# A change to a kernel

A Trainium2 kernel in Tile. Each change is traced through the code before it is run; then its result is given, and at the end why.

## The inputs

From the reference program:

~~~python
kernel_name = 'mk_xattn_ffn_d1_seqx_r8_18c863'
~~~

The reference program's inputs, by name, type and shape:

~~~text
x: float32 [8, 128, 512]
ctx_4096: float32 [8, 128, 512]
mask_1x1xSxS2_bk0: bool [1, 1, 128, 128]
L0_xattn_Wq: float32 [512, 4096]
L0_xattn_Wk: float32 [512, 1024]
L0_xattn_Wv: float32 [512, 1024]
L0_xattn_Wo: float32 [4096, 512]
L0_ffn_w1: float32 [1376, 512]
L0_ffn_w2: float32 [1376, 512]
L0_ffn_w3: float32 [512, 1376]
~~~

## The kernel

This version passes the check below.

~~~python
import math
from contextlib import ExitStack
import numpy as np
import concourse.bass as bass
import concourse.tile as tile
from concourse import mybir
from concourse.masks import make_identity
from concourse._compat import with_exitstack
F32 = mybir.dt.float32
F32R = mybir.dt.float32r
BF16 = mybir.dt.bfloat16
I32 = mybir.dt.int32
U8 = mybir.dt.uint8
AF = mybir.ActivationFunctionType
ALU = mybir.AluOpType
AX = mybir.AxisListType
P = 128
B, T, D = 8, 128, 512
NH, NKV, HD = 32, 8, 128
G = NH // NKV
H = 1376
KT = D // P
NHT = (H + P - 1) // P
EPS = 1e-5
ATTN_MULT = 0.08838834764831845
CAP = 30.0
BLK = 64
NF4 = np.array(
    [-1.0, -0.6961928009986877, -0.5250730514526367, -0.39491748809814453,
     -0.28444138169288635, -0.18477343022823334, -0.09105003625154495, 0.0,
     0.07958029955625534, 0.16093020141124725, 0.24611230194568634,
     0.33791524171829224, 0.44070982933044434, 0.5626170039176941,
     0.7229568362236023, 1.0], dtype=np.float32)
BOUNDS = (NF4[:-1] + NF4[1:]) * np.float32(0.5)
BIG = 2.0 ** 100
NEG = [i for i in range(15) if NF4[i] < 0]
POS = [i for i in range(15) if NF4[i + 1] > 0]
def tables():
    e = np.arange(0, HD, 2, dtype=np.float32)
    inv = (np.float32(1.0) / np.float32(10000.0) ** (e / np.float32(HD))).astype(np.float32)
    phase = np.arange(T, dtype=np.float32)[:, None] * inv[None, :]
    phase = np.tile(phase, (1, 2)).T
    cos, sin = np.cos(phase).astype(np.float32), np.sin(phase).astype(np.float32)
    sgn = sin.copy()
    sgn[:HD // 2] *= -1
    bias = np.array([np.nextafter(BOUNDS[i], np.float32(np.inf)) if i in NEG else -BOUNDS[i]
                     for i in range(15)] + [0], dtype=np.float32) * np.float32(BIG)
    return (np.ascontiguousarray(np.stack([cos, sgn])),
            np.ascontiguousarray(np.broadcast_to(bias, (P, 16))))
@with_exitstack
def block_kernel(ctx: ExitStack, tc: tile.TileContext, x, ctxt, mask, wq, wk, wv, wo, w1, w2, w3,
                 rope_tab, nf_bias, out):
    nc = tc.nc
    V, S, Q, E = nc.vector, nc.scalar, nc.gpsimd, nc.tensor
    cp = ctx.enter_context(tc.tile_pool(name="const", bufs=1))
    dram = ctx.enter_context(tc.tile_pool(name="dram", bufs=1, space=bass.MemoryType.DRAM))
    ps = ctx.enter_context(tc.tile_pool(name="ps", bufs=2, space=bass.MemoryType.PSUM))
    tp = ctx.enter_context(tc.tile_pool(name="tp", bufs=2))
    nf = ctx.enter_context(tc.tile_pool(name="nf", bufs=2))
    def bank(tag, name):
        return ps.tile([P, 512], F32, tag=tag, name=name, bufs=2 if tag in ("q", "tr") else 1)
    w12t_d = dram.tile([NHT, 2, P, 2, KT, P], F32, name="w12t_d")
    kr_d = dram.tile([NKV, 2, P, 512], F32, name="kr_d")
    v_d = dram.tile([NKV, P, B, HD], F32, name="v_d")
    dq3_d = dram.tile([P, 4 * H], F32, name="dq3_d")
    ident = cp.tile([P, P], F32, name="ident")
    make_identity(nc, ident)
    tab = cp.tile([P, 2, T], F32, name="tab")
    bias = cp.tile([P, 16], F32, name="bias")
    acc = [cp.tile([P, D], F32, name=f"acc{b}") for b in range(B)]
    def rsqrt(v, y, n, name):
        i = tp.tile([P, n], I32, tag="rs_i", name=f"i_{name}")
        t = tp.tile([P, n], F32, tag="rs_t", name=f"t_{name}")
        V.tensor_single_scalar(i, v.bitcast(I32), 1, op=ALU.logical_shift_right)
        V.tensor_scalar(y.bitcast(I32), i, -1.0, float(0x5F3759DF), ALU.mult, ALU.add)
        for _ in range(4):
            V.tensor_tensor(t, y, y, ALU.mult)
            V.scalar_tensor_tensor(t, t, -0.5, v, ALU.mult, ALU.mult)
            V.scalar_tensor_tensor(y, t, 1.5, y, ALU.add, ALU.mult)
    class LayerNorm:
        def __init__(self, bs, name):
            self.bs, self.name = list(bs), name
            n = len(self.bs)
            self.mv = tp.tile([P, n, 2], F32, tag="ln_mv", name=f"mv_{name}")
            self.y = tp.tile([P, n], F32, tag="ln_y", name=f"y_{name}")
            v = tp.tile([P, n], F32, tag="ln_v", name=f"v_{name}")
            for i, b in enumerate(self.bs):
                st = tp.tile([P, 6], F32, tag="ln_st", name=f"st_{name}_{b}")
                V.bn_stats(st, acc[b])
                V.bn_aggr(self.mv[:, i], st)
            V.tensor_single_scalar(v, self.mv[:, :, 1], EPS, op=ALU.add)
            rsqrt(v, self.y, n, name)
        def rows(self, b):
            i = self.bs.index(b)
            xn = tp.tile([P, D], F32, tag="t2", name=f"xn_{self.name}_{b}")
            V.tensor_scalar(xn, acc[b], self.mv[:, i, 0:1], self.y[:, i:i + 1], ALU.subtract, ALU.mult)
            return xn
    def split(hi, lo, src, engine):
        S.copy(hi, src)
        engine.tensor_tensor(lo, src, hi, ALU.subtract)
    def transposed(hi, lo, src, name, tag="tr"):
        pt = bank(tag, f"pt_{name}")
        for k in range(KT):
            E.transpose(pt[:, k * P:(k + 1) * P], src[:, k * P:(k + 1) * P], ident)
        split(hi, lo, pt.rearrange("p (k t) -> p k t", k=KT), V)
    def product(out, pairs):
        n = len(pairs)
        for i, ((ah, al), (bh, bl)) in enumerate(pairs):
            E.matmul(out, ah, bl, start=i == 0, stop=False)
            E.matmul(out, ah, bh, start=False, stop=False)
            E.matmul(out, al, bh, start=False, stop=i == n - 1)
    class Unit:
        def __init__(self, i):
            self.i, self.h, self.u = i, i if i < NHT else None, i - NHT
            self.n = 1024 if i < NHT else min(1024, 4 * H - self.u * 1024)
            self.nb = self.n // BLK
        def load(self):
            w = self.w = nf.tile([P, 1024], F32, tag="nf_w", name=f"w_{self.i}", bufs=3)[:, :self.n]
            if self.h is None:
                lo = self.u * 1024
                nc.sync.dma_start(w, w3.rearrange("(p e) h -> p (e h)", e=4)[:, lo:lo + self.n])
                return
            rows = slice(self.h * P, min(H, self.h * P + P))
            n = rows.stop - rows.start
            if n < P:
                Q.memset(w, 0.0)
            for j, src in enumerate((w1, w2)):
                nc.sync.dma_start(w[:n, j * D:(j + 1) * D], src[rows])
        def blocks(self, ap):
            return ap.rearrange("p (b k) -> p b k", k=BLK)
        def each(self, ap):
            return ap.unsqueeze(2).to_broadcast([P, self.nb, BLK])
        def scale(self):
            self.a = nf.tile([P, 16], F32, tag="nf_a", name=f"na_{self.i}")[:, :self.nb]
            r = self.r = nf.tile([P, 16], F32, tag="nf_r", name=f"nr_{self.i}")[:, :self.nb]
            V.tensor_reduce(self.a, self.blocks(self.w), AX.X, ALU.max, apply_absolute_value=True)
            V.tensor_single_scalar(r, self.a, 2.0 ** -126, op=ALU.max)
            V.reciprocal(r, r)
        def normalize(self):
            w = self.blocks(self.w)
            Q.tensor_tensor(w, w, self.each(self.r), ALU.mult)
        def bound(self, i):
            m = nf.tile([P, 1024], BF16, tag="nf_m", name=f"nm_{self.i}_{i}", bufs=3)[:, :self.n]
            up = i in POS
            S.activation(m, self.w, AF.Relu, bias=bias[:, i:i + 1], scale=BIG if up else -BIG)
            step = float(NF4[i + 1] - NF4[i])
            if i == NEG[-1]:
                self.c = nf.tile([P, 1024], F32, tag="nf_c", name=f"nc_{self.i}")[:, :self.n]
                V.tensor_single_scalar(self.c, m, step, op=ALU.min)
            else:
                V.scalar_tensor_tensor(self.c, m, step, self.c, ALU.min,
                                       ALU.subtract if i == POS[0] else ALU.add)
        def finish(self):
            Q.tensor_tensor(self.blocks(self.w), self.blocks(self.c), self.each(self.a), ALU.mult)
        def store(self, j, pool):
            if self.h is None:
                if j == 0:
                    lo = self.u * 1024
                    nc.sync.dma_start(dq3_d[:, lo:lo + self.n], self.w)
                return
            t = pool.tile([P, 2, KT, P], F32R, tag="nf_t", name=f"dqt_{self.h}_{j}")
            transposed(t[:, 0], t[:, 1], self.w[:, j * D:(j + 1) * D], f"h{self.h}_{j}")
            nc.sync.dma_start(w12t_d[self.h, j], t.bitcast(F32))
    units = [Unit(i) for i in range(NHT + 6)]
    def quantize(ids, pool):
        for i in ids:
            u = units[i]
            for k, b in enumerate(NEG[::-1] + POS):
                u.bound(b)
                if k in (5, 8) and i > 0 and i != ids[0]:
                    units[i - 1].store(k // 8, pool)
                if k == 9 and i + 2 < len(units):
                    units[i + 2].load()
                if i + 1 < len(units):
                    if k == 10:
                        units[i + 1].scale()
                    if k == 11:
                        units[i + 1].normalize()
                yield
            u.finish()
        yield
        for j in range(2):
            u.store(j, pool)
            yield
    def pump(stream, n):
        for _ in range(n):
            if next(stream, stream) is stream:
                return
    with ExitStack() as c1:
        a1 = c1.enter_context(tc.tile_pool(name="a1", bufs=1))
        wp = c1.enter_context(tc.tile_pool(name="wp", bufs=2))
        stream = quantize(range(NHT + 2), wp)
        xT = [a1.tile([P, KT, B * T], F32R, name=f"xT_{i}") for i in range(2)]
        cosq = a1.tile([P, T], F32, name="cosq")
        sgnq = a1.tile([P, T], F32, name="sgnq")
        mt = a1.tile([P, T], F32, name="mt")
        qr = {}
        def stage(src, shape, name):
            raw = wp.tile([P, 512], F32, tag="raw", name=f"raw_{name}", bufs=4)
            if len(shape) == 3:
                raw = raw.rearrange("p (k n) -> p k n", k=shape[1])
            nc.sync.dma_start(raw, src)
            return raw
        def columns(w, h, name):
            raw = stage(w[h], [P, KT, HD], name)
            t = wp.tile([P, 2, KT, HD], F32R, tag="wq", name=name, bufs=5)
            return t, lambda: split(t[:, 0], t[:, 1], raw, Q)
        def rope(dst, src, cos, sgn, name):
            hd = HD // 2
            every = lambda ap: ap.unsqueeze(1).to_broadcast([P, 4, T])
            src4 = src.rearrange("p (b t) -> p b t", t=T)
            c = tp.tile([P, 4, T], F32, tag="t1", name=f"rc_{name}")
            s = tp.tile([P, 4, T], F32, tag="t2", name=f"rs_{name}")
            S.copy(s[:hd], src4[hd:])
            S.copy(s[hd:], src4[:hd])
            V.tensor_tensor(c, src4, every(cos), ALU.mult)
            Q.tensor_tensor(s, s, every(sgn), ALU.mult)
            return lambda: V.tensor_tensor(dst, c, s, ALU.add)
        wqt, todo = {}, {}
        def load_q(kv, g):
            wqt[kv, g], todo["q", kv, g] = columns(wq, kv * G + g, f"wq_{kv}_{g}")
        def q_proj(u, g):
            kv, half = divmod(u, 2)
            if g == 0:
                qr[u] = a1.tile([P, 4, G, T], F32, tag="qr", name=f"qr_{u}", bufs=2)
            pq = bank("q", f"pq_{u}_{g}")
            w = wqt[kv, g]
            cols = slice(half * 512, half * 512 + 512)
            product(pq, [((w[:, 0, k], w[:, 1, k]), (xT[0][:, k, cols], xT[1][:, k, cols])) for k in range(KT)])
            return rope(qr[u][:, :, g, :], pq, cosq, sgnq, f"q{u}_{g}")
        with ExitStack() as c3:
            kv1 = c3.enter_context(tc.tile_pool(name="kv1", bufs=2))
            cT = [kv1.tile([P, KT, B * T], F32R, name=f"cT_{i}", bufs=1) for i in range(2)]
            wkt, wvt = {}, {}
            def load_c(half):
                cols = slice(half * 512, half * 512 + 512)
                for k in range(KT):
                    raw = stage(ctxt[k * P:(k + 1) * P, cols], [P, 512], f"c_{half}_{k}")
                    split(cT[0][:, k, cols], cT[1][:, k, cols], raw, V)
            def load_v(j):
                t = wvt[j] = kv1.tile([P, 2, KT, 512], F32R, tag="wv", name=f"wv_{j}", bufs=1)
                for k in range(KT):
                    raw = stage(wv[k * P:(k + 1) * P, j * 512:(j + 1) * 512], [P, 512], f"wv_{j}_{k}")
                    split(t[:, 0, k], t[:, 1, k], raw, Q)
            def k_proj(kv, half):
                cols = slice(half * 512, half * 512 + 512)
                pk = bank("q", f"pk_{kv}_{half}")
                w = wkt[kv]
                product(pk, [((w[:, 0, k], w[:, 1, k]), (cT[0][:, k, cols], cT[1][:, k, cols])) for k in range(KT)])
                kr = kv1.tile([P, 512], F32, tag="kr", name=f"kr_{kv}_{half}")
                rope(kr.rearrange("p (b t) -> p b t", t=T), pk, tab[:, 0], tab[:, 1], f"k{kv}_{half}")()
                nc.sync.dma_start(kr_d[kv, half], kr)
            def v_proj(j, b):
                own = slice(b * T, b * T + T)
                pv = bank("tr", f"pvp_{j}_{b}")
                w = wvt[j]
                product(pv, [((cT[0][:, k, own], cT[1][:, k, own]), (w[:, 0, k], w[:, 1, k])) for k in range(KT)])
                v = kv1.tile([P, 4, HD], F32, tag="v", name=f"v_{j}_{b}")
                S.copy(v, pv.rearrange("p (a d) -> p a d", a=4))
                nc.sync.dma_start(v_d[4 * j:4 * j + 4, :, b, :].rearrange("a p d -> p a d"), v)
            def load_k(kv):
                wkt[kv], later = columns(wk, kv, f"wk_{kv}")
                later()
            load_k(0)
            load_c(0)
            nc.sync.dma_start(tab, rope_tab.rearrange("c d t -> d c t"))
            load_c(1)
            units[0].load()
            nc.sync.dma_start(bias, nf_bias)
            load_v(0)
            units[1].load()
            load_k(1)
            mk8 = a1.tile([P, T], U8, name="mk8")
            nc.sync.dma_start(mk8, mask)
            for b in range(B):
                nc.sync.dma_start(acc[b], x[b])
            units[0].scale()
            units[0].normalize()
            vs = [[0, 1], [2, 3], [4, 5], [6, 7], [], [8, 9, 10], [11, 12, 13], [14, 15]]
            for kv in range(NKV):
                for half in range(2):
                    k_proj(kv, half)
                    pump(stream, 2)
                if 0 < kv and kv + 1 < NKV:
                    load_k(kv + 1)
                for n in vs[kv]:
                    v_proj(*divmod(n, B))
                    pump(stream, 1)
                if kv == 0:
                    mf = a1.tile([P, T], F32, name="mf")
                    V.tensor_copy(mf, mk8)
                    ones = a1.tile([P, P], F32, name="ones")
                    Q.memset(ones, 1.0)
                    pm = bank("s", "pm")
                    E.transpose(pm[:, :T], mf, ident)
                    V.tensor_copy(mt, pm[:, :T])
                    pa = bank("s", "pa")
                    E.matmul(pa[:, :T], ones, mt, start=True, stop=True)
                    some = a1.tile([P, T], F32, name="some")
                    V.tensor_single_scalar(some, pa[:, :T], 1.0, op=ALU.min)
                    V.tensor_tensor(cosq, tab[:, 0], some, ALU.mult)
                    V.tensor_tensor(sgnq, tab[:, 1], some, ALU.mult)
                    V.tensor_scalar(some, some, -1.0, 1.0, ALU.mult, ALU.add)
                    V.tensor_tensor(mt, mt, some, ALU.max)
                if kv == 1:
                    ln = LayerNorm(range(B), "x")
                if 2 <= kv < 6:
                    for b in (2 * kv - 4, 2 * kv - 3):
                        transposed(*(t[:, :, b * T:(b + 1) * T] for t in xT), ln.rows(b), f"x{b}", "s")
                if kv == 3:
                    load_v(1)
                if kv >= 5:
                    for g in ([0], [1], [2, 3])[kv - 5]:
                        load_q(0, g)
                        todo["q", 0, g]()
            for g in range(G):
                q_proj(0, g)()
                pump(stream, 1)
        at = c1.enter_context(tc.tile_pool(name="at", bufs=2))
        wot, krt, vt, em, aT, ad = {}, {}, {}, {}, {}, {}
        def load_o(kv, g):
            h = kv * G + g
            raw = stage(wo[h * HD:(h + 1) * HD], [P, D], f"wo_{kv}_{g}")
            t = wot[kv, g] = at.tile([P, 2, D], F32R, tag="wo", name=f"wo_{kv}_{g}", bufs=8)
            todo["o", kv, g] = lambda: split(t[:, 0], t[:, 1], raw, Q)
        def load_kv(kv):
            for half in range(2):
                krt[kv, half] = at.tile([P, 512], F32, tag="kr", name=f"krt_{kv}_{half}", bufs=4)
                nc.sync.dma_start(krt[kv, half], kr_d[kv, half])
            vt[kv] = at.tile([P, B, HD + 1], F32, tag="v", name=f"vt_{kv}")
            nc.sync.dma_start(vt[kv][:, :, :HD], v_d[kv])
            Q.memset(vt[kv][:, :, HD:], 1.0)
        def where(i):
            u, bb = divmod(i, 4)
            return u, u // 2, (u % 2) * 4 + bb, bb
        def scores(i):
            u, kv, b, bb = where(i)
            pl = bank("s", f"pl_{i}")
            E.matmul(pl, krt[kv, u % 2][:, bb * T:(bb + 1) * T], qr[u][:, bb].rearrange("p g t -> p (g t)"),
                     start=True, stop=True)
            th = at.tile([P, 512], F32, tag="th", name=f"th_{i}", bufs=3)
            S.activation(th, pl, AF.Tanh, scale=ATTN_MULT / CAP)
            S.activation(th, th, AF.Exp, scale=CAP)
            em[i] = th.rearrange("p (g t) -> p g t", g=G)
            Q.tensor_tensor(em[i], em[i], mt.unsqueeze(1).to_broadcast([P, G, T]), ALU.mult)
        def values(i):
            u, kv, b, bb = where(i)
            ad[i] = at.tile([P, G, HD], F32, tag="ad", name=f"ad_{i}")
            pv = ps.tile([P, G, 256], F32, tag="pv", name=f"pv_{i}", bufs=1)
            for g in range(G):
                E.matmul(pv[:, g, :HD + 1], em[i][:, g], vt[kv][:, b], start=True, stop=True)
            rs = tp.tile([P, G], F32, tag="rs", name=f"rs_{i}")
            V.reciprocal(rs.unsqueeze(2), pv[:, :, HD:HD + 1])
            V.tensor_tensor(ad[i], pv[:, :, :HD], rs.unsqueeze(2).to_broadcast([P, G, HD]), ALU.mult)
        def turn(i):
            aT[i] = at.tile([P, 2, G, T], F32R, tag="aT", name=f"aT_{i}")
            transposed(aT[i][:, 0], aT[i][:, 1], ad[i].rearrange("p g d -> p (g d)"), f"a{i}")
        def project(i):
            u, kv, b, bb = where(i)
            po = bank("wo", f"po_{i}")
            product(po, [((aT[i][:, 0, g], aT[i][:, 1, g]), (wot[kv, g][:, 0], wot[kv, g][:, 1]))
                         for g in range(G)])
            V.tensor_tensor(acc[b], acc[b], po, ALU.add)
        load_kv(0)
        for g in range(G):
            load_o(0, g)
            todo["o", 0, g]()
        N = 2 * NKV * 4
        for i in range(N + 3):
            u, kv, b, bb = where(i)
            s8 = i % 8
            more = i < N and kv + 1 < NKV
            if more:
                if s8 == 0:
                    load_kv(kv + 1)
                if s8 < 4:
                    load_q(kv + 1, s8)
                else:
                    load_o(kv + 1, s8 - 4)
            if 0 <= i - 3:
                project(i - 3)
            if 0 <= i - 2 < N:
                turn(i - 2)
            pump(stream, 1)
            added = q_proj(u + 1, bb) if i < N and u + 1 < 2 * NKV else None
            if 0 <= i - 1 < N:
                values(i - 1)
            if i < N:
                scores(i)
            if added:
                added()
            pump(stream, 1 + i % 2)
            if more:
                todo["q" if s8 < 4 else "o", kv + 1, s8 % 4]()
        pump(stream, 10 ** 6)
    f1 = ctx.enter_context(tc.tile_pool(name="f1", bufs=1))
    f2 = ctx.enter_context(tc.tile_pool(name="f2", bufs=2))
    stream = quantize(range(NHT + 2, len(units)), f2)
    hT = f1.tile([P, NHT, B * T], F32, name="hT")
    big = [2, KT, 512]
    def wide(name):
        return f1.tile([P] + big, F32R, tag="big", name=name, bufs=4)
    xT2 = [wide(f"xT2_{i}") for i in range(2)]
    for bs in (range(4), [4], [5], [6], [7]):
        ln = LayerNorm(bs, f"y{bs[0]}")
        for b in bs:
            o = (b % 4) * T
            transposed(*(xT2[b // 4][:, i, :, o:o + T] for i in range(2)), ln.rows(b), f"y{b}", "s")
    w12 = {}
    def gate_up(half, h):
        if h not in w12:
            w12[h] = f2.tile([P, 2, 2, KT, P], F32R, tag="w12", name=f"w12_{h}", bufs=3)
            nc.gpsimd.dma_start(w12[h], w12t_d[h].rearrange("j p i k n -> p j i k n"))
        w = w12[h]
        pg, pu = bank("q", f"pg_{half}_{h}"), bank("tr", f"pu_{half}_{h}")
        for j, p in enumerate((pg, pu)):
            product(p, [((w[:, j, 0, k], w[:, j, 1, k]), (xT2[half][:, 0, k], xT2[half][:, 1, k]))
                        for k in range(KT)])
        sg = tp.tile([P, 512], F32, tag="t1", name=f"sg_{half}_{h}")
        S.activation(sg, pg, AF.Silu)
        V.tensor_tensor(hT[:, h, half * 512:half * 512 + 512], sg, pu, ALU.mult)
    order = [(0, 0), (0, 1), (1, 0), (1, 1)] + [(half, h) for h in range(2, NHT) for half in range(2)]
    for half, h in order:
        gate_up(half, h)
        pump(stream, 3)
    pump(stream, 10 ** 6)
    w3t = [wide(f"w3t_{i}") for i in range((NHT + 3) // 4)]
    def turn_w3(h):
        n = min(P, H - h * P)
        pt = bank(("s", "wo")[h % 2], f"pt3_{h}")
        d3 = f2.tile([P, 4, P], F32, tag="d3", name=f"d3_{h}")[:, :, :n]
        nc.sync.dma_start(d3, dq3_d.rearrange("p (e h) -> p e h", e=4)[:, :, h * P:h * P + n])
        for e in range(4):
            E.transpose(pt[:n, e * P:(e + 1) * P], d3[:, e], ident)
        split(*(w3t[h // 4][:n, i, h % 4].rearrange("p (c e) -> p c e", e=4) for i in range(2)),
              pt[:n].rearrange("p (e c) -> p c e", e=4), V)
    for h in range(NHT):
        turn_w3(h)
    for b in range(B):
        pd = bank("q", f"pd_{b}")
        hs = f2.tile([P, 2, NHT, P], F32R, tag="w12", name=f"hs_{b}", bufs=3)
        split(hs[:, 0], hs[:, 1], hT[:, :, b * T:(b + 1) * T], V)
        pairs = []
        for h in range(NHT):
            n = min(P, H - h * P)
            t = w3t[h // 4]
            pairs.append(((hs[:n, 0, h], hs[:n, 1, h]), (t[:n, 0, h % 4], t[:n, 1, h % 4])))
        product(pd, pairs)
        o = f2.tile([P, D], F32, tag="o", name=f"o_{b}")
        V.tensor_tensor(o, acc[b], pd, ALU.add)
        nc.sync.dma_start(out[b], o)
_INS = ["x", "ctx_4096", "mask_1x1xSxS2_bk0", "L0_xattn_Wq", "L0_xattn_Wk", "L0_xattn_Wv",
        "L0_xattn_Wo", "L0_ffn_w1", "L0_ffn_w2", "L0_ffn_w3"]
def laid_out(name, a):
    if a.dtype == np.bool_:
        return a.reshape(a.shape[-2:])
    if name == "ctx_4096":
        return np.ascontiguousarray(a.reshape(B * T, D).T)
    if name in ("L0_xattn_Wq", "L0_xattn_Wk"):
        return np.ascontiguousarray(a.reshape(KT, P, -1, HD).transpose(2, 1, 0, 3))
    return a
def kernel(**inputs):
    import concourse.bacc as bacc
    from concourse.bass_utils import run_bass_kernel_spmd
    nc = bacc.Bacc("TRN2", target_bir_lowering=False, num_devices=1)
    arrays, args = {}, []
    for name in _INS:
        arrays[f"in_{name}"] = laid_out(name, np.ascontiguousarray(inputs[name]))
    arrays["in_rope"], arrays["in_bias"] = tables()
    for name, a in arrays.items():
        args.append(nc.dram_tensor(name, a.shape, mybir.dt.from_np(a.dtype), kind="ExternalInput").ap())
    args.append(nc.dram_tensor("out", (B, T, D), F32, kind="ExternalOutput").ap())
    with tile.TileContext(nc) as tc:
        block_kernel(tc, *args)
    r = run_bass_kernel_spmd(nc, [arrays], core_ids=[0])
    return r.results[0]["out"]
~~~

## The check

Each version is built for the chip and then run in the instruction-level simulator with its race detector on. The run must end, and the outputs must be finite and agree with the reference within bounds. A version can fail by a data race, a semaphore race, a deadlock, NaN or inf, wrong values, a read of memory that it has not written, or a refusal by the build. The simulator fills memory that was never written with NaN and refuses most reads of bytes that still belong to an earlier tile. Tile gives a tile its slot at its first write; tiles of one tag take their slots in the order in which the code first writes them, while other ready work may be reordered; a deadlock over slots is found when the kernel is built.

## Change 1, to the kernel above

~~~diff
--- before.py
+++ after.py
@@ -57,6 +57,8 @@
     ps = ctx.enter_context(tc.tile_pool(name="ps", bufs=2, space=bass.MemoryType.PSUM))
     tp = ctx.enter_context(tc.tile_pool(name="tp", bufs=2))
     nf = ctx.enter_context(tc.tile_pool(name="nf", bufs=2))
+    xp = ctx.enter_context(tc.tile_pool(name="xp", bufs=2))
+    ctx.enter_context(tc.manual_schedule())
     def bank(tag, name):
         return ps.tile([P, 512], F32, tag=tag, name=name, bufs=2 if tag in ("q", "tr") else 1)
     w12t_d = dram.tile([NHT, 2, P, 2, KT, P], F32, name="w12t_d")
@@ -152,23 +154,23 @@
                                        ALU.subtract if i == POS[0] else ALU.add)
         def finish(self):
             Q.tensor_tensor(self.blocks(self.w), self.blocks(self.c), self.each(self.a), ALU.mult)
-        def store(self, j, pool):
+        def store(self, j):
             if self.h is None:
                 if j == 0:
                     lo = self.u * 1024
                     nc.sync.dma_start(dq3_d[:, lo:lo + self.n], self.w)
                 return
-            t = pool.tile([P, 2, KT, P], F32R, tag="nf_t", name=f"dqt_{self.h}_{j}")
+            t = nf_t[0].tile([P, 2, KT, P], F32R, tag="nf_t", name=f"dqt_{self.h}_{j}")
             transposed(t[:, 0], t[:, 1], self.w[:, j * D:(j + 1) * D], f"h{self.h}_{j}")
             nc.sync.dma_start(w12t_d[self.h, j], t.bitcast(F32))
+    nf_t = []
     units = [Unit(i) for i in range(NHT + 6)]
-    def quantize(ids, pool):
-        for i in ids:
-            u = units[i]
+    def quantize():
+        for i, u in enumerate(units):
             for k, b in enumerate(NEG[::-1] + POS):
                 u.bound(b)
-                if k in (5, 8) and i > 0 and i != ids[0]:
-                    units[i - 1].store(k // 8, pool)
+                if k in (5, 8) and i > 0:
+                    units[i - 1].store(k // 8)
                 if k == 9 and i + 2 < len(units):
                     units[i + 2].load()
                 if i + 1 < len(units):
@@ -180,17 +182,19 @@
             u.finish()
         yield
         for j in range(2):
-            u.store(j, pool)
-            yield
-    def pump(stream, n):
+            u.store(j)
+        yield
+    stream = quantize()
+    def pump(n):
         for _ in range(n):
-            if next(stream, stream) is stream:
-                return
+            next(stream, None)
+    def wide(name, pool=xp):
+        return pool.tile([P, 2, KT, 512], F32R, tag="wide", name=name)
     with ExitStack() as c1:
+        wp = c1.enter_context(tc.tile_pool(name="wp", bufs=2))
         a1 = c1.enter_context(tc.tile_pool(name="a1", bufs=1))
-        wp = c1.enter_context(tc.tile_pool(name="wp", bufs=2))
-        stream = quantize(range(NHT + 2), wp)
-        xT = [a1.tile([P, KT, B * T], F32R, name=f"xT_{i}") for i in range(2)]
+        nf_t.append(wp)
+        xT = [wide(f"xT_{i}") for i in range(2)]
         cosq = a1.tile([P, T], F32, name="cosq")
         sgnq = a1.tile([P, T], F32, name="sgnq")
         mt = a1.tile([P, T], F32, name="mt")
@@ -224,98 +228,130 @@
             if g == 0:
                 qr[u] = a1.tile([P, 4, G, T], F32, tag="qr", name=f"qr_{u}", bufs=2)
             pq = bank("q", f"pq_{u}_{g}")
-            w = wqt[kv, g]
-            cols = slice(half * 512, half * 512 + 512)
-            product(pq, [((w[:, 0, k], w[:, 1, k]), (xT[0][:, k, cols], xT[1][:, k, cols])) for k in range(KT)])
-            return rope(qr[u][:, :, g, :], pq, cosq, sgnq, f"q{u}_{g}")
+            w, t = wqt[kv, g], xT[half]
+            product(pq, [((w[:, 0, k], w[:, 1, k]), (t[:, 0, k], t[:, 1, k])) for k in range(KT)])
+            return lambda: rope(qr[u][:, :, g, :], pq, cosq, sgnq, f"q{u}_{g}")
         with ExitStack() as c3:
             kv1 = c3.enter_context(tc.tile_pool(name="kv1", bufs=2))
             cT = [kv1.tile([P, KT, B * T], F32R, name=f"cT_{i}", bufs=1) for i in range(2)]
             wkt, wvt = {}, {}
             def load_c(half):
                 cols = slice(half * 512, half * 512 + 512)
-                for k in range(KT):
-                    raw = stage(ctxt[k * P:(k + 1) * P, cols], [P, 512], f"c_{half}_{k}")
-                    split(cT[0][:, k, cols], cT[1][:, k, cols], raw, V)
+                raws = [stage(ctxt[k * P:(k + 1) * P, cols], [P, 512], f"c_{half}_{k}") for k in range(KT)]
+                return [lambda k=k, raw=raw: split(cT[0][:, k, cols], cT[1][:, k, cols], raw, V)
+                        for k, raw in enumerate(raws)]
             def load_v(j):
                 t = wvt[j] = kv1.tile([P, 2, KT, 512], F32R, tag="wv", name=f"wv_{j}", bufs=1)
-                for k in range(KT):
-                    raw = stage(wv[k * P:(k + 1) * P, j * 512:(j + 1) * 512], [P, 512], f"wv_{j}_{k}")
-                    split(t[:, 0, k], t[:, 1, k], raw, Q)
+                raws = [stage(wv[k * P:(k + 1) * P, j * 512:(j + 1) * 512], [P, 512], f"wv_{j}_{k}")
+                        for k in range(KT)]
+                return [lambda k=k, raw=raw: split(t[:, 0, k], t[:, 1, k], raw, Q) for k, raw in enumerate(raws)]
+            def load_k(kv):
+                wkt[kv], later = columns(wk, kv, f"wk_{kv}")
+                return [later]
             def k_proj(kv, half):
                 cols = slice(half * 512, half * 512 + 512)
                 pk = bank("q", f"pk_{kv}_{half}")
                 w = wkt[kv]
                 product(pk, [((w[:, 0, k], w[:, 1, k]), (cT[0][:, k, cols], cT[1][:, k, cols])) for k in range(KT)])
-                kr = kv1.tile([P, 512], F32, tag="kr", name=f"kr_{kv}_{half}")
-                rope(kr.rearrange("p (b t) -> p b t", t=T), pk, tab[:, 0], tab[:, 1], f"k{kv}_{half}")()
-                nc.sync.dma_start(kr_d[kv, half], kr)
+                def later():
+                    kr = kv1.tile([P, 512], F32, tag="kr", name=f"kr_{kv}_{half}")
+                    add = rope(kr.rearrange("p (b t) -> p b t", t=T), pk, tab[:, 0], tab[:, 1], f"k{kv}_{half}")
+                    def last():
+                        add()
+                        nc.sync.dma_start(kr_d[kv, half], kr)
+                    return last
+                return later
             def v_proj(j, b):
                 own = slice(b * T, b * T + T)
                 pv = bank("tr", f"pvp_{j}_{b}")
                 w = wvt[j]
                 product(pv, [((cT[0][:, k, own], cT[1][:, k, own]), (w[:, 0, k], w[:, 1, k])) for k in range(KT)])
-                v = kv1.tile([P, 4, HD], F32, tag="v", name=f"v_{j}_{b}")
-                S.copy(v, pv.rearrange("p (a d) -> p a d", a=4))
-                nc.sync.dma_start(v_d[4 * j:4 * j + 4, :, b, :].rearrange("a p d -> p a d"), v)
-            def load_k(kv):
-                wkt[kv], later = columns(wk, kv, f"wk_{kv}")
-                later()
-            load_k(0)
-            load_c(0)
+                def later():
+                    v = kv1.tile([P, 4, HD], F32, tag="v", name=f"v_{j}_{b}")
+                    S.copy(v, pv.rearrange("p (a d) -> p a d", a=4))
+                    return lambda: nc.sync.dma_start(
+                        v_d[4 * j:4 * j + 4, :, b, :].rearrange("a p d -> p a d"), v)
+                return later
+            mk8 = a1.tile([P, T], U8, name="mk8")
+            def masks():
+                mf = a1.tile([P, T], F32, name="mf")
+                V.tensor_copy(mf, mk8)
+                ones = a1.tile([P, P], F32, name="ones")
+                Q.memset(ones, 1.0)
+                pm = bank("s", "pm")
+                E.transpose(pm[:, :T], mf, ident)
+                V.tensor_copy(mt, pm[:, :T])
+                pa = bank("wo", "pa")
+                E.matmul(pa[:, :T], ones, mt, start=True, stop=True)
+                some = a1.tile([P, T], F32, name="some")
+                V.tensor_single_scalar(some, pa[:, :T], 1.0, op=ALU.min)
+                V.tensor_tensor(cosq, tab[:, 0], some, ALU.mult)
+                V.tensor_tensor(sgnq, tab[:, 1], some, ALU.mult)
+                V.tensor_scalar(some, some, -1.0, 1.0, ALU.mult, ALU.add)
+                V.tensor_tensor(mt, mt, some, ALU.max)
+            def normal(b):
+                own = slice(b % 4 * T, b % 4 * T + T)
+                transposed(xT[b // 4][:, 0, :, own], xT[b // 4][:, 1, :, own], ln[0].rows(b), f"x{b}",
+                           ("s", "wo")[b % 2])
+            def loads():
+                for b in range(B):
+                    nc.sync.dma_start(acc[b], x[b])
+                units[0].load()
+                units[1].load()
+                nc.sync.dma_start(bias, nf_bias)
+                nc.sync.dma_start(mk8, mask)
+            def first():
+                units[0].scale()
+                units[0].normalize()
+            def load_first_q(g):
+                load_q(0, g)
+                return [todo["q", 0, g]]
+            ln = []
+            ks = [(kv, half) for kv in range(NKV) for half in range(2)]
+            tiles = [("k", 0, 0), ("k", 1, 0), ("k", 0, 1), ("k", 1, 1), ("v", 0, 0), ("v", 0, 1)]
+            rest = ks[4:]
+            tiles += [("k",) + rest[0], ("k",) + rest[1], ("v", 0, 2), ("v", 0, 3), ("k",) + rest[2], ("k",) + rest[3],
+                      ("v", 0, 4), ("v", 0, 5), ("k",) + rest[4], ("k",) + rest[5], ("v", 0, 6), ("v", 0, 7)]
+            tiles += [("k",) + r for r in rest[6:10]]
+            tiles += [("v", 1, 0), ("v", 1, 1), ("k",) + rest[10], ("v", 1, 2), ("v", 1, 3), ("k",) + rest[11]]
+            tiles += [("v", 1, b) for b in range(4, 8)] + [("q", 0, g) for g in range(G)]
+            make = {"k": k_proj, "v": v_proj, "q": q_proj}
+            seen = [t[0] for t in tiles]
+            assert len(tiles) == 36
+            loading = {0: lambda: load_c(1), 1: lambda: load_k(2), 2: lambda: load_v(0), 4: loads, 8: lambda: load_k(3),
+                       12: lambda: load_k(4), 15: lambda: load_k(5), 17: lambda: load_k(6), 18: lambda: load_v(1),
+                       20: lambda: load_k(7), 24: lambda: load_first_q(0), 26: lambda: load_first_q(1),
+                       28: lambda: load_first_q(2), 30: lambda: load_first_q(3)}
+            now = load_k(0) + load_c(0)
             nc.sync.dma_start(tab, rope_tab.rearrange("c d t -> d c t"))
-            load_c(1)
-            units[0].load()
-            nc.sync.dma_start(bias, nf_bias)
-            load_v(0)
-            units[1].load()
-            load_k(1)
-            mk8 = a1.tile([P, T], U8, name="mk8")
-            nc.sync.dma_start(mk8, mask)
-            for b in range(B):
-                nc.sync.dma_start(acc[b], x[b])
-            units[0].scale()
-            units[0].normalize()
-            vs = [[0, 1], [2, 3], [4, 5], [6, 7], [], [8, 9, 10], [11, 12, 13], [14, 15]]
-            for kv in range(NKV):
-                for half in range(2):
-                    k_proj(kv, half)
-                    pump(stream, 2)
-                if 0 < kv and kv + 1 < NKV:
-                    load_k(kv + 1)
-                for n in vs[kv]:
-                    v_proj(*divmod(n, B))
-                    pump(stream, 1)
-                if kv == 0:
-                    mf = a1.tile([P, T], F32, name="mf")
-                    V.tensor_copy(mf, mk8)
-                    ones = a1.tile([P, P], F32, name="ones")
-                    Q.memset(ones, 1.0)
-                    pm = bank("s", "pm")
-                    E.transpose(pm[:, :T], mf, ident)
-                    V.tensor_copy(mt, pm[:, :T])
-                    pa = bank("s", "pa")
-                    E.matmul(pa[:, :T], ones, mt, start=True, stop=True)
-                    some = a1.tile([P, T], F32, name="some")
-                    V.tensor_single_scalar(some, pa[:, :T], 1.0, op=ALU.min)
-                    V.tensor_tensor(cosq, tab[:, 0], some, ALU.mult)
-                    V.tensor_tensor(sgnq, tab[:, 1], some, ALU.mult)
-                    V.tensor_scalar(some, some, -1.0, 1.0, ALU.mult, ALU.add)
-                    V.tensor_tensor(mt, mt, some, ALU.max)
-                if kv == 1:
-                    ln = LayerNorm(range(B), "x")
-                if 2 <= kv < 6:
-                    for b in (2 * kv - 4, 2 * kv - 3):
-                        transposed(*(t[:, :, b * T:(b + 1) * T] for t in xT), ln.rows(b), f"x{b}", "s")
-                if kv == 3:
-                    load_v(1)
-                if kv >= 5:
-                    for g in ([0], [1], [2, 3])[kv - 5]:
-                        load_q(0, g)
-                        todo["q", 0, g]()
-            for g in range(G):
-                q_proj(0, g)()
-                pump(stream, 1)
+            now += load_k(1)
+            for f in now:
+                f()
+            due, later, last, evac = [], [], [], None
+            for n, (what, i, j) in enumerate(tiles):
+                if n in loading:
+                    due += loading[n]() or []
+                new = make[what](i, j)
+                if evac:
+                    last.append(evac())
+                evac = new
+                for f in due[:4 if n < 4 else 2]:
+                    f()
+                due = due[4 if n < 4 else 2:]
+                if n == 7:
+                    first()
+                if n == 9:
+                    masks()
+                if n == 11:
+                    ln.append(LayerNorm(range(B), "x"))
+                if 14 <= n < 30 and n % 2 == 0:
+                    normal((n - 14) // 2)
+                if n >= 12:
+                    pump(1)
+                for f in last:
+                    f()
+                last = []
+            evac()()
         at = c1.enter_context(tc.tile_pool(name="at", bufs=2))
         wot, krt, vt, em, aT, ad = {}, {}, {}, {}, {}, {}
         def load_o(kv, g):
@@ -366,6 +402,13 @@
             load_o(0, g)
             todo["o", 0, g]()
         N = 2 * NKV * 4
+        xT2 = {}
+        def normal2(b):
+            if b % 4 == 0:
+                xT2[b // 4] = wide(f"xT2_{b // 4}")
+            t = xT2[b // 4]
+            own = slice(b % 4 * T, b % 4 * T + T)
+            return lambda xn: transposed(t[:, 0, :, own], t[:, 1, :, own], xn, f"y{b}", "tr" if b < 4 else ("s", "wo")[b % 2])
         for i in range(N + 3):
             u, kv, b, bb = where(i)
             s8 = i % 8
@@ -381,51 +424,43 @@
                 project(i - 3)
             if 0 <= i - 2 < N:
                 turn(i - 2)
-            pump(stream, 1)
-            added = q_proj(u + 1, bb) if i < N and u + 1 < 2 * NKV else None
+            pump(1)
+            turned = q_proj(u + 1, bb)() if i < N and u + 1 < 2 * NKV else None
             if 0 <= i - 1 < N:
                 values(i - 1)
             if i < N:
                 scores(i)
-            if added:
-                added()
-            pump(stream, 1 + i % 2)
+            if turned:
+                turned()
+            pump(2)
             if more:
                 todo["q" if s8 < 4 else "o", kv + 1, s8 % 4]()
-        pump(stream, 10 ** 6)
-    f1 = ctx.enter_context(tc.tile_pool(name="f1", bufs=1))
+            if 0 <= i - 60 < 4:
+                xn = LayerNorm([i - 60], f"y{i - 60}").rows(i - 60)
+                normal2(i - 60)(xn)
     f2 = ctx.enter_context(tc.tile_pool(name="f2", bufs=2))
-    stream = quantize(range(NHT + 2, len(units)), f2)
-    hT = f1.tile([P, NHT, B * T], F32, name="hT")
-    big = [2, KT, 512]
-    def wide(name):
-        return f1.tile([P] + big, F32R, tag="big", name=name, bufs=4)
-    xT2 = [wide(f"xT2_{i}") for i in range(2)]
-    for bs in (range(4), [4], [5], [6], [7]):
-        ln = LayerNorm(bs, f"y{bs[0]}")
-        for b in bs:
-            o = (b % 4) * T
-            transposed(*(xT2[b // 4][:, i, :, o:o + T] for i in range(2)), ln.rows(b), f"y{b}", "s")
+    f1 = ctx.enter_context(tc.tile_pool(name="f1", bufs=2))
+    hT = [f1.tile([P, min(4, NHT - i), B * T], F32, name=f"hT_{i}", bufs=1) for i in range(0, NHT, 4)]
     w12 = {}
+    def load_w12(h):
+        w12[h] = f2.tile([P, 2, 2, KT, P], F32R, tag="w12", name=f"w12_{h}", bufs=3)
+        nc.gpsimd.dma_start(w12[h], w12t_d[h].rearrange("j p i k n -> p j i k n"))
     def gate_up(half, h):
         if h not in w12:
-            w12[h] = f2.tile([P, 2, 2, KT, P], F32R, tag="w12", name=f"w12_{h}", bufs=3)
-            nc.gpsimd.dma_start(w12[h], w12t_d[h].rearrange("j p i k n -> p j i k n"))
-        w = w12[h]
+            load_w12(h)
+        w, t = w12[h], xT2[half]
         pg, pu = bank("q", f"pg_{half}_{h}"), bank("tr", f"pu_{half}_{h}")
-        for j, p in enumerate((pg, pu)):
-            product(p, [((w[:, j, 0, k], w[:, j, 1, k]), (xT2[half][:, 0, k], xT2[half][:, 1, k]))
-                        for k in range(KT)])
-        sg = tp.tile([P, 512], F32, tag="t1", name=f"sg_{half}_{h}")
-        S.activation(sg, pg, AF.Silu)
-        V.tensor_tensor(hT[:, h, half * 512:half * 512 + 512], sg, pu, ALU.mult)
-    order = [(0, 0), (0, 1), (1, 0), (1, 1)] + [(half, h) for h in range(2, NHT) for half in range(2)]
-    for half, h in order:
-        gate_up(half, h)
-        pump(stream, 3)
-    pump(stream, 10 ** 6)
-    w3t = [wide(f"w3t_{i}") for i in range((NHT + 3) // 4)]
+        for i, p in enumerate((pg, pu)):
+            product(p, [((w[:, i, 0, k], w[:, i, 1, k]), (t[:, 0, k], t[:, 1, k])) for k in range(KT)])
+        def later():
+            sg = tp.tile([P, 512], F32, tag="t1", name=f"sg_{half}_{h}")
+            S.activation(sg, pg, AF.Silu)
+            V.tensor_tensor(hT[h // 4][:, h % 4, half * 512:half * 512 + 512], sg, pu, ALU.mult)
+        return later
+    w3t = {}
     def turn_w3(h):
+        if h % 4 == 0:
+            w3t[h // 4] = wide(f"w3t_{h // 4}", f1 if h < 8 else xp)
         n = min(P, H - h * P)
         pt = bank(("s", "wo")[h % 2], f"pt3_{h}")
         d3 = f2.tile([P, 4, P], F32, tag="d3", name=f"d3_{h}")[:, :, :n]
@@ -434,17 +469,43 @@
             E.transpose(pt[:n, e * P:(e + 1) * P], d3[:, e], ident)
         split(*(w3t[h // 4][:n, i, h % 4].rearrange("p (c e) -> p c e", e=4) for i in range(2)),
               pt[:n].rearrange("p (e c) -> p c e", e=4), V)
-    for h in range(NHT):
-        turn_w3(h)
+    hs = {}
+    def split_h(b):
+        t = hs[b] = f2.tile([P, 2, NHT, P], F32R, tag="w12", name=f"hs_{b}", bufs=3)
+        for i, ht in enumerate(hT):
+            n = ht.shape[1]
+            split(t[:, 0, 4 * i:4 * i + n], t[:, 1, 4 * i:4 * i + n], ht[:, :, b * T:(b + 1) * T], V)
+    order = [(0, 0), (0, 1), (1, 0), (1, 1)]
+    for h in range(2, NHT - 2):
+        order += [(0, h), (1, h)]
+    order += [(0, NHT - 2), (0, NHT - 1), (1, NHT - 2), (1, NHT - 1)]
+    load_w12(0)
+    load_w12(1)
+    later = None
+    for n, (half, h) in enumerate(order):
+        new = gate_up(half, h)
+        if n < 2:
+            for b in (4 + 2 * n, 5 + 2 * n):
+                normal2(b)(LayerNorm([b], f"y{b}").rows(b))
+        if later:
+            later()
+        later = new
+        pump(3 if n < 16 else 10 ** 6 if n == 16 else 0)
+        if n % 2 == 1 and h + 1 < NHT and h + 1 not in w12:
+            load_w12(h + 1)
+        for k in {17: (0, 1), 18: (2, 3), 19: (4, 5), 20: (6, 7), 21: (8, 9, 10)}.get(n, ()):
+            turn_w3(k)
+    later()
+    split_h(0)
     for b in range(B):
+        if b + 1 < B:
+            split_h(b + 1)
         pd = bank("q", f"pd_{b}")
-        hs = f2.tile([P, 2, NHT, P], F32R, tag="w12", name=f"hs_{b}", bufs=3)
-        split(hs[:, 0], hs[:, 1], hT[:, :, b * T:(b + 1) * T], V)
         pairs = []
         for h in range(NHT):
             n = min(P, H - h * P)
             t = w3t[h // 4]
-            pairs.append(((hs[:n, 0, h], hs[:n, 1, h]), (t[:n, 0, h % 4], t[:n, 1, h % 4])))
+            pairs.append(((hs[b][:n, 0, h], hs[b][:n, 1, h]), (t[:n, 0, h % 4], t[:n, 1, h % 4])))
         product(pd, pairs)
         o = f2.tile([P, D], F32, tag="o", name=f"o_{b}")
         V.tensor_tensor(o, acc[b], pd, ALU.add)
~~~

### Trace

1. Diff in order.
- Pools: `xp` (bufs 2) and `tc.manual_schedule()`.
- `store` takes its pool from `nf_t[0]`; one `quantize()` covers all 17 units; `pump(n)`; `wide`.
- `wp` opens before `a1`; `xT` becomes two "wide" tiles, one per half.
- `q_proj`, `k_proj` and `v_proj` return deferred evacuations; `load_c`, `load_v` and `load_k` return deferred splits.
- The phase 1 loop becomes a 36-entry `tiles` list with `loading` and `due`.
- Main loop: `turned`, `pump(2)`, `normal2` at i = 60..63.
- FFN: `hT` in three tiles, `load_w12`, `w3t` across `f1` and `xp`, `split_h` one batch ahead.

2. Tile list. After the six leading entries, `rest` holds 12 k pairs. k(2,*) falls at n=6,7; k(3,*) at 10,11; k(4,*) at 14,15; k(5,*) and k(6,*) at 18..21; v(1,0), v(1,1) at 22,23; k(7,0) at 24; k(7,1) at 27; v(1,4..7) at 28..31; q at 32..35. That is 36, so the assert holds.

3. Is each operand split before its product? k(0,0) and k(1,0) use `now`. At n=0 `load_c(1)` gives four splits, and `due[:4 if n < 4 else 2]` runs all four before k(0,1) at n=2. `load_v(0)` at n=2 runs four; v(0,0) is n=4. wk_3 at 8 is used at 10, wk_4 at 12 for 14, wk_5 at 15 for 18, wk_6 at 17 for 20, wk_7 at 20 for 24. `load_v(1)` at 18 runs two splits there and two at 19; its single slot was last read by v(0,7) at n=17. Every read has a writer.

4. Tag "wq", bufs 5: wk_5 takes wk_0's slot (last read n=2), wk_6 takes wk_1's (n=3), wk_7 takes wk_2's (n=7). wq_0_0 at 24 takes wk_3's (n=11), wq_0_3 at 30 takes wk_6's (n=21). In the main loop the split for (1,1) at i=1 follows `q_proj(1,0)` at i=0, the last read of (0,0). No overlap.

5. Tag "raw", bufs 4. The prologue stages wk_0, c_0_0..c_0_3, wk_1: six DMAs before `for f in now`. Does the fifth hang? c_0_3 needs wk_0's raw released, and that reader is written later in the code. The SP queue waits there; the readers are S and Q, whose splits need only the first DMA, already ahead on SP. wk_1 likewise waits for c_0_0, read by S and V. The per-engine graph has no cycle. How `manual_schedule` treats a slot released by a later line is not printed; a strict single global order would refuse this.

6. The same shape appears at i=8: `load_kv(2)` writes vt_2 into vt_0's slot, while `values(7)` reads vt_0 later in that iteration. SP waits for the E matmuls, and Q's memset of the ones column waits too. Before `values(7)` E has `project(5)`, `turn(6)`, possibly a store transpose, and `q_proj`; these use aT_5, ad_6, a `w` finished in an earlier pump, and wq split earlier. em[7] was multiplied on Q at i=7. None needs SP or Q past the waiting instructions, so this too has no engine cycle.

7. PSUM: q 2, tr 2, s 1, wo 1, and pv [P,4,256] of 4 KiB, 2 banks: eight. Deferral: at n, `new` takes the slot of the tile two back in its tag, evacuated earlier; then `evac()` empties n-1. Does a store contend for "tr" in phase 1? `pump(1)` starts at n=12; the first store is the 21st step, n=32, when v(1,7) has just been copied. In the FFN pu_n is pending across one step and the remaining units (h None) use no bank.

8. Tags "t1" and "t2", bufs 2: at n=14 the rope's `s` stays live until `last`, while `normal(0)` takes the other slot. The next `s` reuses one whose add has run. Closed.

9. Mask and norm: mk8 is loaded at n=4, `masks()` at 9, cosq is first read by the rope of n=32. acc is loaded at 4, `LayerNorm` at 11, `normal` at 14..28, so xT half 0 is complete before n=32 and half 1 before u=1.

10. Stream: 7 + 8 = 15 steps per unit. Phase 1 pumps 24 (n=12..35), the main loop 67 × 3 = 201, total 225, exactly units 0..14. Unit 10's stores come in unit 11, inside c1, while `wp` is open. The remaining 30 steps and tail fit 48 pumps plus `10 ** 6` at n=16; turn_w3 begins at 17. dq3_d and w12t_d are written before their readers. `next(stream, None)` after the end is harmless.

11. xT reuse: xT_0 is last read by u=14 (i=52..55), xT_1 by u=15 (i=56..59). xT2_0 is first written at i=60. `LayerNorm([i - 60])` needs acc[0], whose last project, 56, ran at i=59; at i=63, acc[3] got project(59) at i=62. xT2_1 is written at n=0,1 and read at n=2.

12. FFN slots: `order` has 4 + 14 + 4 = 22 entries. w12_2 loads at n=1; w12_3 at n=5 takes w12_0's slot, read last at n=2; w12_9 at 17; w12_10 at 19 takes w12_7's. hs_0, hs_1, hs_2 take w12_8, w12_9, w12_10, and hs_3 follows product 0. w3t_2 at n=21 takes xT2_0's slot, last read at n=19. hT shapes 4, 4, 3 match `ht.shape[1]`; the last block reads 96 partitions.

13. Space, attention phase, bytes: cp 17,984; tp 8,704; nf 26,880; xp 32,768; wp 36,864; a1 19,584; at 67,648: 210,432. The limit is about 208 KiB. The xT move is neutral. FFN: 86,336 + f2 41,984 + f1 77,824 = 206,144. Both fit.

14. Operand legality: Q still touches only SBUF tiles in rope, splits of raw and normalization; PSUM sources split on S and V, as the Trainium skill's PSUM page requires of GpSimd-free access. Matmul groups each fill one own bank, start on the first.

15. Weighing: no stale, unwritten or misindexed read was found. The riskiest accesses are the fifth raw and vt_2, whose slots are freed by later lines; the engines that free them do not wait on the blocked queues, which closes the cycle question. The residual risk is a refusal of that order as a slot deadlock. Forecast: a pass.

Verdict before the run: it passes the check (chance of passing: 64 in 100).

### Result

The version passed the check.

## Why change 1 passed

A near version deadlocked:

~~~text
DeadlockException: Deadlock detected!
Tile pt_y6_6355 (needed by I-6356, InstMatmult from kernel.py::106) is waiting for a slot of tag 'tr' of pool 'ps' (bufs=2); all of that tag's slots are held by pu_0_0_6203, pu_0_1_6305.
If the tiles on a line above must be live at the same time, raise bufs= for their tag or give some of them another tag.
  line 534, in kernel: with tile.TileContext(nc) as tc:
~~~

From that version to this one:

~~~diff
--- before.py
+++ after.py
@@ -409,5 +409,5 @@
             t = xT2[b // 4]
             own = slice(b % 4 * T, b % 4 * T + T)
-            return lambda xn: transposed(t[:, 0, :, own], t[:, 1, :, own], xn, f"y{b}", "tr")
+            return lambda xn: transposed(t[:, 0, :, own], t[:, 1, :, own], xn, f"y{b}", "tr" if b < 4 else ("s", "wo")[b % 2])
         for i in range(N + 3):
             u, kv, b, bb = where(i)
~~~

The easiest place to break is the start of the FFN loop. `gate_up` takes one `tr` bank per step (`pu`), and `later` reads it one step late: at n=1, `if later:` stands after the `normal2` calls. At n=0, `pu_0_0` holds one of two `tr` slots. At n=1, `pu_0_1` takes the other, and `normal2(6)` runs before `pu_0_0` is read.

The near version gave `normal2` the tag `tr` for every b. Its message says `pt_y6_6355` waits for `tr`, held by `pu_0_0_6203` and `pu_0_1_6305`. The code shows why no slot is freed: the V and S instructions of `later` come after the V and S split of `pt_y6`, and that split needs the E transposes which wait for the slot. At n=0 the two transposes could share the spare `tr` slot in turn, so `pt_y6` is the first stuck.

Here `"tr" if b < 4 else ("s", "wo")[b % 2]` sends b=4 and 6 to `s`, 5 and 7 to `wo`. Those were last used by `scores` and `project`, each transpose's split precedes the next use, and `turn_w3` starts only at n=17.

The rule (under `tc.manual_schedule()`, a tag deadlocks when the instructions that would free its slots are queued behind the one that waits for a slot) comes from the message and the code's order.

On a chip. No chip run of this version is shown, and a pass in the simulator leaves that open.

The trace in hindsight. The outcome was right, but no step checked the place that nearly failed. Step 7 noted that "pu_n is pending across one step" and then weighed only the store banks, not `normal2(6)`; step 15 called the fifth raw and vt_2 riskiest.

Step 8 is false: "at n=14 the rope's `s` stays live". At n=14 `evac` is that of v(0,5); a rope and `normal` first meet at n=16.

Step 14 is false: "Matmul groups each fill one own bank". In `values`, pv is [P, 4, 256] F32, so two groups share each 2 KiB bank.

The other recounts hold, space included. The pass settles the doubt of steps 5 and 15: raw and vt_2, whose slots later lines free, are not refused.

To carry over. When evacuation of a two-slot PSUM tag is deferred by a step, list every tile of that tag written between the two, and check that the instruction freeing a slot is not queued behind one that waits for it.
